# A change to a kernel

A Trainium2 kernel in Tile for eight cores. Each change is traced through the code before it is run; then its result is given, and at the end why.

## The inputs

From the reference program:

~~~python
kernel_name = 'mk_conv_preact_d1_conv_nhwc256_de0d3d'
~~~

The reference program's inputs, by name, type and shape, before any split over the cores:

~~~text
x: bfloat16 [4, 64, 64, 256]
L0_conv_coarse: bfloat16 [4, 32, 32, 256]
L0_conv_attend_w: bfloat16 [256, 256]
L0_conv_select_w: bfloat16 [256, 256]
L0_conv_offset_w: bfloat16 [512, 512]
L0_conv_om_w: bfloat16 [3, 3, 512, 216]
L0_conv_om_b: bfloat16 [216]
L0_conv_dcn_w: bfloat16 [3, 3, 256, 256]
L0_conv_dcn_b: bfloat16 [256]
~~~

## The kernel

This version passes the check below. Parts that the changes do not touch are left out, as marked.

~~~python
from contextlib import ExitStack
import ml_dtypes
import numpy as np
import concourse.bass as bass
import concourse.tile as tile
from concourse import mybir
from concourse.libnrt import (
    PhysicalAddress,
    get_dma_mask_from_physical,
    logical_to_physical_core_id,
)
BF = mybir.dt.bfloat16
F32 = mybir.dt.float32
U16 = mybir.dt.uint16
ALU = mybir.AluOpType
ACTF = mybir.ActivationFunctionType
PSUM = bass.MemoryType.PSUM
SP = mybir.EngineType.SP
POOL = mybir.EngineType.Pool
H = W = 64
C = 256
NG, NK = 8, 9
GK = NG * NK
HALF_ROWS = 32
TROWS, TCOLS = 50, 42
REACH = 8
WROWS = 24
WIN = WROWS * TCOLS
IDX_MAX = 22 * TCOLS + 40
MAGIC = 12582912.0
NBLK = 8
OMS = 216 // 8
UPC = 6 * 64 + 6 * 32
def input_shard_spec():
    b = ("core_a", "core_b")
    return {
        "x": (b, None, None, None),
        "L0_conv_coarse": (b, None, None, None),
        "L0_conv_om_w": (None, None, None, ("core_a", "core_b", "hbm")),
    }
def _consts():
    bf = ml_dtypes.bfloat16
    p = np.arange(128)
    eye = np.eye(128, dtype=np.float32)
    perm = (p[:, None] == ((p % 8) * 16 + p // 8)[None, :]).astype(np.float32)
    mats = np.concatenate([eye, -TCOLS * perm, -perm], axis=1).astype(bf)
    hx = np.zeros((32, 64), np.float32)
    for u in range(64):
        i = u // 2
        o = i - 1 if u % 2 == 0 else i + 1
        hx[i, u] += 0.75
        hx[min(max(o, 0), 31), u] += 0.25
    def up_matrix(shift, lo, hi, first):
        m = np.zeros((4, 32, 6, 64), np.float32)
        n = np.zeros((4, 32, 6, 32), np.float32)
        for j in range(6):
# ... lines 57 to 59 left out
            i = u // 2
            o = i - 1 if u % 2 == 0 else i + 1
            if lo == 0:
                o = min(max(o, 0), 31)
            for row, wt in ((i, 0.75), (o, 0.25)):
                m[row - first, :, j, :] += wt * hx
                n[row - first, :, j, :] += wt * np.eye(32, dtype=np.float32)
        return np.concatenate([m.reshape(128, 384), n.reshape(128, 192)], axis=1)
    mid = up_matrix(1 + 2 * 8, -100, 200, 8)
    ups = np.zeros((2, 2, 128, UPC), np.float32)
    ups[0, 0] = up_matrix(-3, 0, 64, 0)
    ups[1, 0] = mid
# ... lines 72 to 75 left out
    tab = np.zeros((2, 128, 20), np.float32)
    for h in range(2):
        for q in range(8):
            tab[h, :, q] = 32 * h + 4 * q + p // 32 + 1
        for s in range(2):
            tab[h, :, 8 + s] = 32 * s + p % 32 + 1
        tab[h, :, 10] = h
        tab[h, :, 11] = 1 - h
        ky = np.minimum(p // 8, 8) // 3 - 1
        for blk in range(8):
            rb, s = blk // 2, blk % 2
            start = 32 * h + 8 * rb + ky - REACH
            colbase = -1 if s == 0 else 23
            tab[h, :, 12 + blk] = IDX_MAX - ((63 - start) * TCOLS + 63 - colbase)
    grp = (p[:, None] // 8 == p[None, :] // 8).astype(np.float32) / (8.0 * H * W)
    kc = np.zeros((1, 216), np.float32)
    for ch in range(144):
        k = (ch // 2) % 9
        kc[0, ch] = (k // 3 - 1) if ch % 2 == 0 else (k % 3 - 1)
    hup = np.zeros((4, 32, 3, 2, 4, 32), np.float32)
    for kx in range(3):
# ... lines 97 to 103 left out
    for r in range(8):
        pair[r, :, r // 2 * 2 : r // 2 * 2 + 2] = 1.0
    return mats, ups, tab, grp, kc.astype(bf), pair, hup.reshape(128, 768).astype(bf)
def kernel(tc, ins, outs):
    nc = tc.nc
    V, A, P, T, S = nc.vector, nc.scalar, nc.gpsimd, nc.tensor, nc.sync
    x, coarse = ins["x"], ins["L0_conv_coarse"]
    out = outs[0]
    mats_np, ups_np, tab_np, grp_np, kc_np, pair_np, hup_np = _consts()
    mats_d = nc.inline_tensor(mats_np, name="c_mats")
    ups_d = nc.inline_tensor(ups_np, name="c_ups")
    tab_d = nc.inline_tensor(tab_np, name="c_tab")
    grp_d = nc.inline_tensor(grp_np, name="c_grp")
    pair_d = nc.inline_tensor(pair_np, name="c_pair")
    hup_d = nc.inline_tensor(hup_np, name="c_hup")
    kc_d = nc.inline_tensor(kc_np, name="c_kc")
    group = [list(range(8))]
    recv = nc.dram_tensor("recv", [4, H, W, C], BF, kind="Internal")
    iscr = [nc.dram_tensor(f"iscr{b}", [GK, 16, 32], U16, kind="Internal") for b in range(NBLK)]
    spid = S.partition_id()
    h = S.snap(spid % 2)
    with ExitStack() as top:
        const = top.enter_context(tc.tile_pool(name="const", bufs=1))
        wk = top.enter_context(tc.tile_pool(name="wk", bufs=1))
        wp3 = top.enter_context(tc.tile_pool(name="wp3", bufs=1))
        psp = top.enter_context(tc.tile_pool(name="psp", bufs=1, space=PSUM))
        mats = const.tile([128, 384], BF, name="mats")
        ident, mrow, mcol = mats[:, 0:128], mats[:, 128:256], mats[:, 256:384]
        tab = const.tile([128, 20], F32, name="tab")
        brow = const.tile([128, 216], BF, name="brow")
        ones = const.tile([128, 128], BF, name="ones")
        dcnb = const.tile([128, 2], BF, name="dcnb")
        sel = const.tile([128, 2, C], BF, name="sel")
        tabs = [
            const.tile([128, TROWS, TCOLS, 2], BF, name="tabL"),
            const.tile([128, TROWS, TCOLS, 2], BF, name="tabR"),
        ]
        Wf = const.tile([128, 2, 8, 2 * 9 * OMS], BF, name="Wf")
        Wd = const.tile([128, 9, 2, C], BF, name="Wd")
        xs = const.tile([128, 3, 2, 2, 34, 32], BF, name="xs")
        cv = const.tile([128, 2, 34, 32], BF, name="cv")
        zs = const.tile([128, 8, 8, 3, OMS], BF, name="zs")
        hup = const.tile([128, 3, 2, 128], BF, name="hup")
        fcx = const.tile([128, 16, C], BF, name="fcx")
        small = const.tile([128, 64], F32, name="small")
        def bank(name="ps"):
            return psp.tile([128, 512], F32, name=name, tag="ps", bufs=3)
        def zquad(q, later=None):
            for half in range(2):
                z = bank("z")
                n = 0
                for c in range(2):
                    for ky in range(3):
                        l = cv[:, c, 4 * q + ky : 4 * q + ky + 4, :].rearrange("p r c -> p (r c)")
                        w0 = (c * 9 + 3 * ky) * OMS
                        T.matmul(
                            z[:, 0 : 12 * OMS],
                            l,
                            Wf[:, 1, 4 * half : 4 * half + 4, w0 : w0 + 3 * OMS],
                            start=n == 0,
                            stop=n == 5,
                        )
                        n += 1
                if later is None:
                    zstore(q, half, z)
                else:
                    zlate.append((q, half, z))
        def zstore(q, half, z):
            A.copy(zs[:, q, 4 * half : 4 * half + 4].rearrange("p r k m -> p (r k m)"), z[:, 0 : 12 * OMS])
        zlate = []
        def conv_tile(b, t, om):
            rb, s = b // 2, b % 2
            o = om[:, t, 0:216]
            T.matmul(o, ones[:], brow[:], start=True, stop=False)
            for kx in range(3):
                T.matmul(o, hup[:, kx, s, :], zs[:, 2 * rb + t, :, kx, :], start=False, stop=False)
            for kt in range(2):
                for k in range(9):
                    r = 8 * rb + 4 * t + k // 3
                    l = xs[:, k % 3, kt, s, r : r + 4, :].rearrange("p r c -> p (r c)")
                    w0 = (kt * 9 + k) * OMS
                    T.matmul(o, l, Wf[:, 0, :, w0 : w0 + OMS], start=False, stop=kt == 1 and k == 8)
        def new_om():
            return psp.tile([128, 2, 256], F32, name="om", tag="om", bufs=2)
        class Prep:
            def __init__(self, b, om):
                self.b, self.om = b, om
            def coords(self):
                b, om = self.b, self.om
                rb, s = b // 2, b % 2
                u = wk.tile([128, 2, GK, 2], F32, name="u")
                uv = u[:].rearrange("p t (k g) y -> p t k g y", g=NG)
                for t in range(2):
                    q = om[:, t, 0:144].rearrange("p (g k y) -> p k g y", k=NK, y=2)
                    A.activation(uv[:, t, :, :, 0], q[:, :, :, 0], ACTF.Relu, bias=tab[:, 2 * rb + t : 2 * rb + t + 1])
                    A.activation(uv[:, t, :, :, 1], q[:, :, :, 1], ACTF.Relu, bias=tab[:, 8 + s : 9 + s])
                self.v = wk.tile([128, 2, GK, 2], F32, name="v")
                A.activation(self.v[:], u[:], ACTF.Relu, bias=small[:, 32:33], scale=-1.0)
                self.m = wk.tile([128, 2, GK], BF, name="m")
                A.activation(
                    self.m[:].rearrange("p t (k g) -> p t k g", g=NG),
                    om[:, :, 144:216].rearrange("p t (g k) -> p t k g", k=NK),
                    ACTF.Sigmoid,
                )
            def round(self):
                r = wk.tile([128, 2, GK, 2], F32, name="r")
                V.tensor_scalar(r[:], self.v[:], -0.5, MAGIC, ALU.add, ALU.add)
                self.nn = wk.tile([128, 2, 2, GK], BF, name="nn")
                A.activation(
                    self.nn[:].rearrange("p t y e -> p t e y"), r[:], ACTF.Identity, bias=small[:, 33:34]
                )
            def index(self):
                b, nn = self.b, self.nn
                ip = bank("ip")
                for t in range(2):
                    o = ip[0:GK, 0:256].rearrange("p (l h) -> p l h", h=16)[:, :, 8 * t : 8 * t + 8]
                    T.matmul(o, nn[:, t, 0], mrow, start=True, stop=False)
                    T.matmul(o, nn[:, t, 1], mcol, start=False, stop=True)
                sidx = wk.tile([GK, 16, 16], F32, name="sidx")
                A.activation(
                    sidx[:],
                    ip[0:GK, 0:256].rearrange("p (l h) -> p l h", h=16),
                    ACTF.Relu,
                    bias=tab[0:GK, 12 + b : 13 + b],
                    scale=-1.0,
                )
                self.ixt = wk.tile([GK, 16, 2, 16], U16, name="ixt")
                for y in range(2):
                    A.activation(
                        self.ixt[:, :, y], sidx[:], ACTF.Relu, bias=small[0:GK, 35 + y : 36 + y], scale=-1.0
                    )
            def index_store(self):
                S.dma_start(out=iscr[self.b][:], in_=self.ixt[:].rearrange("e l y i -> e l (y i)"))
            def index_direct(self, lo, hi):
                if lo == 0:
                    self.ix = wk.tile([128, NK, 32], U16, name="ix", bufs=2)
                for k in range(lo, hi):
                    S.dma_start(
                        out=self.ix[:, k, :], in_=self.ixt[NG * k : NG * k + NG].rearrange("g l y i -> g l (y i)")
                    )
            def index_load(self):
                b = self.b
                self.ix = wk.tile([128, NK, 32], U16, name="ix", bufs=2)
                S.dma_start(out=self.ix[:], in_=iscr[b][:].rearrange("(k g) l i -> (g l) k i", g=NG))
            def frac(self):
                self.fr = wk.tile([128, 2, 2, GK], BF, name="fr")
                nv = self.nn[:].rearrange("p t y e -> p t e y")
                V.tensor_tensor(self.fr[:].rearrange("p t y e -> p t e y"), self.v[:], nv, ALU.subtract)
            def wy0(self):
                self.wy = wk.tile([128, 2, 2, GK], BF, name="wy")
                V.tensor_tensor(self.wy[:, :, 0], self.m[:], self.fr[:, :, 0], ALU.mult)
            def wy1(self):
                V.tensor_tensor(self.wy[:, :, 1], self.m[:], self.wy[:, :, 0], ALU.subtract)
            def w40(self):
                self.w4 = wk.tile([128, 2, 2, 2, GK], BF, name="w4")
                fx = self.fr[:, :, 1].unsqueeze(2).broadcast_to([128, 2, 2, GK])
                V.tensor_tensor(self.w4[:, :, 0], self.wy[:], fx, ALU.mult)
            def w41(self):
                V.tensor_tensor(self.w4[:, :, 1], self.wy[:], self.w4[:, :, 0], ALU.subtract)
            def weights(self):
                self.frac()
                self.wy0()
                self.wy1()
                self.w40()
                self.w41()
            def weights_t(self, both=False):
                self.wT = wk.tile([GK, 2, 512, 2], BF, name="wT", bufs=2)
                for y in range(2):
                    wp = bank("wp")
                    for xx in range(2):
                        for t in range(2):
                            o = wp[0:GK].rearrange("p (n x) -> p n x", x=2)[:, 128 * t : 128 * t + 128, xx]
                            T.matmul(o, self.w4[:, t, xx, y], ident, start=True, stop=True)
                    (V.tensor_copy if both and y else A.copy)(
                        self.wT[:, y], wp[0:GK].unsqueeze(2).broadcast_to([GK, 512, 2])
                    )
        def load_x(b):
            for t in range(2):
                r = 8 * (b // 2) + 4 * t
                S.dma_start(
                    out=fcx[:, 2 * b + t, :],
                    in_=x[0, bass.ds(h * 32 + r, 4), 32 * (b % 2) : 32 * (b % 2) + 32, :],
                )
        preps = {}
        w3s = {}
        def load_w(j):
            b, k3 = j // 3, j % 3
            if b >= NBLK:
                return
            w3 = w3s[j] = wp3.tile([128, 3, 2048], BF, name="w3", bufs=3)
            wT = preps[b].wT
            for kk in range(3):
                k = 3 * k3 + kk
                S.dma_start(
                    out=w3[:, kk],
                    in_=wT[NG * k : NG * k + NG]
                    .rearrange("g y n d -> g (y n d)")
                    .unsqueeze(1)
                    .broadcast_to([NG, 16, 2048]),
                )
        with ExitStack() as st:
            sp = st.enter_context(tc.tile_pool(name="start", bufs=1))
            attw = sp.tile([128, 2, C], BF, name="attw")
            offx = sp.tile([128, 2, 512], BF, name="offx")
            offc = sp.tile([128, 2, 512], BF, name="offc")
            omw = sp.tile([128, 9, 4 * OMS], BF, name="omw")
            wmine = sp.tile([128, 2, 2 * 9 * OMS], BF, name="wmine")
            selT = sp.tile([128, 2, C], BF, name="selT")
            AT = sp.tile([128, 4, 512], BF, name="AT")
            grp = sp.tile([128, 128], F32, name="grp")
            dg = sp.tile([128, 2, 128], F32, name="dg")
            mfb = sp.tile([128, 2], BF, name="mfb")
            part = sp.tile([128, 4], F32, name="part")
            parts = sp.tile([128, 8, 4], F32, name="parts")
            picked = sp.tile([128, 4, 8], F32, name="picked")
            pair = sp.tile([128, 8], F32, name="pair")
            xo = sp.tile([128, 16, 258], BF, name="xo")
            xh = sp.tile([128, C], BF, name="xh")
            xT = sp.tile([128, 2, 34, W], BF, name="xT")
            sp.tile([128, 4600], BF, name="pad")
            cg = sp.tile([128, 9, C], BF, name="cg")
            ups = sp.tile([128, 3, UPC], BF, name="ups")
            manual = tc.manual_schedule(
                engines={mybir.EngineType.PE, mybir.EngineType.DVE, SP, mybir.EngineType.Activation, POOL}
            )
            st.enter_context(manual)
            V.memset(ones[:], 1.0)
            V.memset(brow[:], 0.0)
            V.memset(small[:, 32:33], 65.0)
            V.memset(small[:, 33:34], -MAGIC)
            V.memset(small[:, 22:24], -0.5)
            V.memset(small[:, 35:36], float(IDX_MAX))
            V.memset(small[:, 36:37], float(IDX_MAX + TCOLS))
            V.memset(xo[:, :, 0:1], 1.0)
            V.memset(xo[:, :, 257:258], 1.0)
            P.memset(xs[:, 0, :, 0, :, 0:1], 0.0)
            P.memset(xs[:, 2, :, 1, :, 31:32], 0.0)
            P.memset(tabs[0][:, :, 0, :], 0.0)
            P.memset(tabs[1][:, :, 41, :], 0.0)
            apid = A.partition_id()
            ha = A.snap(apid % 2)
            offw = ins["L0_conv_offset_w"]
            base = [(11, 0), (14, 0), (16, 1), (16, 4), (16, 7), (16, 10), (15, 13), (12, 16), (9, 19)]
            def load_coarse(g):
                mul, off = base[g]
                S.dma_start(
                    out=cg[:, g, :],
                    in_=coarse[0, bass.ds(h * mul + off, 4), :, :].rearrange("r w c -> (r w) c"),
                )
            S.dma_start(out=sel[:], in_=ins["L0_conv_select_w"].rearrange("(t p) f -> p t f", p=128))
# ... lines 354 to 356 left out
            S.dma_start(out=offc[:], in_=offw[256:512, :].rearrange("(p t) f -> p t f", t=2))
            A.dma_start(out=ups[:], in_=ups_d[bass.ds(ha, 1), :, :].rearrange("o p (v n) -> (o p) v n", v=3))
            A.activation(small[:, 34:35], small[:, 32:33], ACTF.Sigmoid)
            load_coarse(1)
            load_coarse(2)
# ... lines 362 to 366 left out
            A.dma_start(out=attw[:], in_=ins["L0_conv_attend_w"].rearrange("(t p) f -> p t f", p=128))
            A.dma_start(out=tab[:], in_=tab_d[bass.ds(ha, 1), :, :].rearrange("o p c -> (o p) c"))
            A.dma_start(out=hup[:], in_=hup_d[:, :].rearrange("p (k s c) -> p k s c", k=3, s=2))
            A.dma_start(out=pair[:], in_=pair_d[bass.ds(apid, 1), :, :].rearrange("o p c -> (o p) c"))
# ... lines 371 to 385 left out
            with tc.collective(replica_groups=group, shared_outs=[Wf[:], parts[:]], sems=3) as wcc:
# ... lines 387 to 415 left out
                def table(g):
                    v = {1: 1, 6: 2}.get(g, 0)
                    nr = 6 if g < 8 else 2
                    r0 = 6 * g
                    msk = tab[:, 10:11] if g == 0 else tab[:, 11:12] if g >= 7 else None
                    for c in range(2):
                        ps = bank()
                        T.matmul(ps[:, 0 : nr * 64], cg[:, g, c:C:2], ups[:, v, 0 : nr * 64], start=True, stop=True)
                        psv = ps[:, 0 : nr * 64].rearrange("p (r w) -> p r w", w=W)
                        o = tabs[0][:, r0 : r0 + nr, 1:42, c]
                        i = psv[:, :, 0:41]
                        if msk is None:
                            A.copy(o, i)
                        else:
                            A.activation(o, i, ACTF.Copy, scale=msk)
                        o = tabs[1][:, r0 : r0 + nr, 0:41, c]
                        i = psv[:, :, 23:64]
                        if msk is None:
                            V.tensor_copy(o, i)
                        else:
                            V.tensor_scalar(o, i, msk, None, ALU.mult)
                def vertical(g):
                    v = {1: 1, 6: 2}.get(g, 0)
                    r0 = 6 * g - 8
                    lo = max(-r0, 0)
                    ps = bank()
                    for c in range(2):
                        T.matmul(ps[:, 192 * c : 192 * c + 192], cg[:, g, c:C:2], ups[:, v, 384:UPC], start=True, stop=True)
                    (A.copy if g % 2 else V.tensor_copy)(
                        cv[:, :, r0 + lo : r0 + 6, :],
                        ps[:, 0:384].rearrange("p (t r w) -> p t r w", t=2, w=32)[:, :, lo:6, :],
                    )
                vertical(1)
                vertical(2)
                gram = [psp.tile([128, 512], F32, name=f"gram{c}", tag="dp", bufs=2) for c in range(2)]
                def stats(t, i, first, last):
                    T.matmul(gram[0][:, 0:129], t[:, i, 1:129], t[:, i, 0:129], start=first, stop=last)
                    T.matmul(gram[1][:, 0:129], t[:, i, 129:257], t[:, i, 129:258], start=first, stop=last)
# ... lines 454 to 485 left out
            for half in (1, 0):
                wcc.wait_inc(wcc.sems[half], 16, acquire=[Wf[:, half]])
            wcc.wait_inc(wcc.sems[2], 16, acquire=[parts[:]])
            table(0)
            om0, om1 = new_om(), new_om()
# ... lines 491 to 499 left out
            pst = psp.tile([128, 2, C], F32, name="pst", tag="f", bufs=1).rearrange("p t c -> p (t c)")
# ... lines 501 to 518 left out
            def normalized(s, lo, hi, engs):
                for c in range(2):
                    for kx in (1, 0, 2):
                        a = 32 * s + kx - 1
                        a0, a1 = max(a, 0), min(a + 32, 64)
                        o = xs[:, kx, c, s, lo:hi, a0 - a : a1 - a]
                        i = xT[:, c, lo:hi, a0:a1]
                        if engs[c] is A:
                            A.activation(o, i, ACTF.Identity, bias=nb[:, c : c + 1], scale=sc[:, c : c + 1])
                        else:
                            engs[c].tensor_scalar(o, i, sc[:, c : c + 1], nb[:, c : c + 1], ALU.mult, ALU.add)
                if lo == 0 or hi == 34:
                    row, msk = (0, 10) if lo == 0 else (33, 11)
                    hv = xs[:, :, :, s, row, :].rearrange("p a b w -> p (a b) w")
                    engs[1 if engs[1] is P else 0].tensor_scalar(hv, hv, tab[:, msk : msk + 1], None, ALU.mult)
            normalized(0, 0, 10, (V, A))
            for q in zlate:
                zstore(*q)
            table(1)
            conv_tile(0, 0, om0)
            table(2)
            table(3)
            conv_tile(0, 1, om0)
            table(4)
            normalized(1, 0, 10, (V, V))
# ... lines 544 to 548 left out
            normalized(0, 10, 34, (V, P))
            p0.coords()
            p0.round()
            conv_tile(1, 0, om1)
            p0.index()
            p0.index_direct(0, 3)
            p0.weights()
            p0.weights_t(True)
            load_w(0)
            p0.index_direct(3, 9)
            load_w(1)
            load_w(2)
            table(5)
            table(6)
            conv_tile(1, 1, om1)
            normalized(1, 10, 34, (V, P))
            V.tensor_copy(small[:, 24:26], dcnb[:])
            p1.coords()
            table(7)
            table(8)
            for g in (3, 4, 5, 6):
                vertical(g)
            p1.round()
            p1.index()
            p1.index_store()
            p1.index_load()
            zquad(2)
        with ExitStack() as st:
            gp = st.enter_context(tc.tile_pool(name="gp", bufs=1, reuse_waits="tile"))
            def gather(b, k3):
                rb, s = b // 2, b % 2
                words = tabs[s][:].rearrange("p r c e -> p (r c e)").bitcast(F32)
                g3 = gp.tile([128, 3, 2048], BF, name="g3", bufs=3)
                for kk in range(3):
                    k = 3 * k3 + kk
                    r0 = (8 * rb + k // 3) * TCOLS
                    P.indirect_copy(
                        g3[:, kk].bitcast(F32).rearrange("p (n e) -> p n e", e=2),
                        words[:, r0 : r0 + WIN].rearrange("p (n e) -> p n e", e=2),
                        preps[b].ix[:, k, :],
                        True,
                    )
                return g3
            def blend_taps(g3, w3):
                s3 = gp.tile([128, 3, 1024], BF, name="s3", bufs=3)
                for kk in range(3):
                    V.tensor_tensor(g3[:, kk], g3[:, kk], w3[:, kk], ALU.mult)
                    V.tensor_tensor(s3[:, kk], g3[:, kk, 0:1024], g3[:, kk, 1024:2048], ALU.add)
                return s3
            def blend(g3, w3, xsum, between=None, between2=None):
                V.tensor_tensor(g3[:], g3[:], w3[:], ALU.mult)
                if between:
                    between()
                s3 = gp.tile([128, 3, 1024], BF, name="s3", bufs=3)
                if xsum:
                    V.tensor_tensor(g3[:, :, 0:1024], g3[:, :, 0:1024], g3[:, :, 1024:2048], ALU.add)
                    if between2:
                        between2()
                    gv = g3[:, :, 0:1024].rearrange("p k (n x e) -> p k n x e", x=2, e=2)
                    o = s3[:, :, 0:512].rearrange("p k (n e) -> p k n e", e=2)
                    V.tensor_tensor(o, gv[:, :, :, 0], gv[:, :, :, 1], ALU.add)
                else:
                    V.tensor_tensor(s3[:], g3[:, :, 0:1024], g3[:, :, 1024:2048], ALU.add)
                return s3
            def dcn(dp, s3, k3, xsum):
                n = 1 if xsum else 2
                for kk in range(3):
                    for e in range(2):
                        for half in range(2):
                            for xx in range(n):
                                T.matmul(
                                    dp[:, half, :],
                                    Wd[:, 3 * k3 + kk, e, half * 128 : half * 128 + 128],
                                    s3[:, kk, 2 * xx + e : 512 * n : 2 * n],
                                    start=(k3 + kk + e + half + xx == 0),
                                    stop=(k3 == 2 and kk == 2 and e == 1 and half == 1 and xx == n - 1),
                                )
            def base(b):
                rb, s = b // 2, b % 2
                f = psp.tile([128, 2, C], F32, name="f", tag="f", bufs=1)
                for t in range(2):
                    r = 8 * rb + 4 * t + 1
                    for c in range(2):
                        l = xs[:, 1, c, s, r : r + 4, :].rearrange("p r c -> p (r c)")
                        T.matmul(f[:, t], l, sel[:, c, :], start=t + c == 0, stop=False)
                    T.matmul(f[:, t], ident, fcx[:, 2 * b + t, :], start=False, stop=False)
                return f
            def finish(b, f, rr):
                for t in range(2):
                    for half in range(2):
                        T.matmul(
                            f[:, t, half * 128 : half * 128 + 128],
                            rr[:, half, 128 * t : 128 * t + 128],
                            ident,
                            start=False,
                            stop=t + half == 2,
                        )
                A.copy(fcx[:, 2 * b : 2 * b + 2], f[:])
            def rect(bi, h0, b):
                rb, s = b // 2, b % 2
                return recv[
                    bi, 32 * h0 + 8 * rb : 32 * h0 + 8 * rb + 8, 32 * s : 32 * s + 32, :
                ].rearrange("(t r) w c -> r w t c", t=2)
            def rows_of(dram, b):
                rb, s = b // 2, b % 2
                return dram[:].rearrange("b (h r) w c -> (b h) r w c", h=2)[1:8, 8 * rb : 8 * rb + 8, 32 * s : 32 * s + 32, :]
            def send(cc, j, blocks, late=()):
                for arm in tc.SwitchCoreId([POOL], n=128):
                    me = arm.logical % 8
                    root = arm.logical - me
                    if me == 0:
                        if j == 0:
                            cc.wait_entry_barrier(synchronizes=[recv[:]])
                        total = sum(
                            bin(get_dma_mask_from_physical(logical_to_physical_core_id(root + q), arm.pa.phys)).count("1")
                            for q in range(1, 8)
                        )
                        if blocks:
                            cc.wait_inc(cc.sems[j], total * len(blocks), acquire=[rows_of(recv, b) for b in blocks])
                        for b in late:
                            P.dma_start(out=rows_of(out, b), in_=rows_of(recv, b))
                        continue
                    phys = logical_to_physical_core_id(root)
                    pa = PhysicalAddress.from_phys(phys)
                    mask = get_dma_mask_from_physical(arm.pa.phys, phys)
                    for b in blocks:
                        cc.remote_dma(
                            rect(me // 2, me % 2, b),
                            fcx[:, 2 * b : 2 * b + 2, :],
                            remote_sem=cc.sems[j],
                            pid=pa.pnc,
                            routing_id=pa.rid,
                            dma_engine_mask=mask,
                        )
                for b in blocks:
                    for t in range(2):
                        r = 8 * (b // 2) + 4 * t
                        S.dma_start(out=out[0, r : r + 4, 32 * (b % 2) : 32 * (b % 2) + 32, :], in_=fcx[:, 2 * b + t, :])
            sends = {b: ([b - 1], [b - 2] if b > 1 else []) for b in range(1, 7)}
            sends[7] = ([6], [5, 6])
            engines = {mybir.EngineType.PE, mybir.EngineType.DVE, SP, mybir.EngineType.Activation, POOL}
            with tc.collective(replica_groups=group, shared_outs=[recv[:]], sems=8) as cc:
                with tc.manual_schedule(engines=engines):
                    om = new_om()
                    conv_tile(2, 0, om)
                    zquad(3)
                    last = None
                    load_x(0)
                    nsent = 0
                    for b in range(NBLK):
                        dp = psp.tile([128, 2, C], F32, name="dp", tag="dp", bufs=2)
                        nxt = None
                        prv = preps.get(b + 1)
                        xsum = (False, b < NBLK - 2, False)
                        if b + 2 < NBLK:
                            conv_tile(b + 2, 1, om)
                            nxt = preps[b + 2] = Prep(b + 2, om)
                            nxt.coords()
                        g3 = gather(b, 0)
                        if b == 0:
                            s3 = blend_taps(g3, w3s[0])
                            p1.frac()
                            p1.wy0()
                            p1.wy1()
                            p1.w40()
                        else:
                            s3 = blend(g3, w3s[3 * b], xsum[0], prv.w40 if prv else None)
                        if b + 1 < NBLK:
                            load_x(b + 1)
                        if prv:
                            prv.w41()
                        if last:
                            finish(*last)
                        if prv:
                            prv.weights_t()
                        load_w(3 * b + 3)
                        dcn(dp, s3, 0, xsum[0])
                        g3 = gather(b, 1)
                        s3 = blend(g3, w3s[3 * b + 1], xsum[1], None, nxt.round if nxt else None)
                        load_w(3 * b + 4)
                        dcn(dp, s3, 1, xsum[1])
                        if b + 4 < 8:
                            zquad(b + 4)
                        if nxt:
                            nxt.index()
                            nxt.index_store()
                        if b + 3 < NBLK:
                            om = new_om()
                            conv_tile(b + 3, 0, om)
                        f = base(b)
                        g3 = gather(b, 2)
                        if b in sends:
                            send(cc, nsent, *sends[b])
                            nsent += 1
                        if b == NBLK - 1:
                            s3 = blend_taps(g3, w3s[3 * b + 2])
                        else:
                            s3 = blend(g3, w3s[3 * b + 2], xsum[2], nxt.frac if nxt else None)
                        load_w(3 * b + 5)
                        if nxt:
                            nxt.index_load()
                            nxt.wy0()
                            nxt.wy1()
                        dcn(dp, s3, 2, xsum[2])
                        rr = wk.tile([128, 2, C], BF, name="rr", bufs=2)
                        for half in range(2):
                            A.activation(rr[:, half], dp[:, half], ACTF.Relu, bias=small[:, 24 + half : 25 + half])
                        last = (b, f, rr)
                    finish(*last)
                    send(cc, nsent, [7], [7])
~~~

## The check

Each version is built for the chip and then run in the instruction-level simulator with its race detector on. The run must end, and the outputs must be finite and agree with the reference within bounds. A version can fail by a data race, a semaphore race, a deadlock, NaN or inf, wrong values, a read of memory that it has not written, or a refusal by the build. The simulator fills memory that was never written with NaN and refuses most reads of bytes that still belong to an earlier tile. Tile gives a tile its slot at its first write; tiles of one tag take their slots in the order in which the code first writes them, while other ready work may be reordered; a deadlock over slots is found when the kernel is built.

## Change 1, to the kernel above

~~~diff
--- before.py
+++ after.py
@@ -27,6 +27,8 @@
 WROWS = 24
 WIN = WROWS * TCOLS
 IDX_MAX = 22 * TCOLS + 40
+FCOLS = 66
+FMAX = 64 * FCOLS + 64
 MAGIC = 12582912.0
 NBLK = 8
 OMS = 216 // 8
@@ -119,6 +121,7 @@
     kc_d = nc.inline_tensor(kc_np, name="c_kc")
     group = [list(range(8))]
     recv = nc.dram_tensor("recv", [4, H, W, C], BF, kind="Internal")
+    recv_far = nc.dram_tensor("recv_far", [4, H, W, C], BF, kind="Internal")
     iscr = [nc.dram_tensor(f"iscr{b}", [GK, 16, 32], U16, kind="Internal") for b in range(NBLK)]
     spid = S.partition_id()
     h = S.snap(spid % 2)
@@ -146,6 +149,11 @@
         hup = const.tile([128, 3, 2, 128], BF, name="hup")
         fcx = const.tile([128, 16, C], BF, name="fcx")
         small = const.tile([128, 64], F32, name="small")
+        reach = const.tile([128, 2 * NBLK], F32, name="reach")
+        reachs = const.tile([128, 8, 1], F32, name="reachs")
+        reach1 = const.tile([128, 1], F32, name="reach1")
+        far = const.tile([128, 1], BF, name="far")
+        farn = const.tile([128, 1], mybir.dt.int32, name="farn")
         def bank(name="ps"):
             return psp.tile([128, 512], F32, name=name, tag="ps", bufs=3)
         def zquad(q, later=None):
@@ -186,8 +194,19 @@
         def new_om():
             return psp.tile([128, 2, 256], F32, name="om", tag="om", bufs=2)
         class Prep:
-            def __init__(self, b, om):
-                self.b, self.om = b, om
+            def __init__(self, b, om, whole=None):
+                self.b, self.om, self.whole = b, om, whole
+            def farthest(self):
+                for i in range(2):
+                    past = wk.tile([128, 2, 144], BF, name="past")
+                    A.activation(
+                        past[:],
+                        self.om[:, :, 0:144],
+                        ACTF.Relu,
+                        bias=small[:, 40:41],
+                        scale=1.0 - 2 * i,
+                        accum_out=reach[:, 2 * self.b + i : 2 * self.b + i + 1],
+                    )
             def coords(self):
                 b, om = self.b, self.om
                 rb, s = b // 2, b % 2
@@ -213,24 +232,27 @@
                     self.nn[:].rearrange("p t y e -> p t e y"), r[:], ACTF.Identity, bias=small[:, 33:34]
                 )
             def index(self):
-                b, nn = self.b, self.nn
+                b, nn, row = self.b, self.nn, mrow
+                origin, top = tab[0:GK, 12 + b : 13 + b], 35
+                if self.whole is not None:
+                    row, origin, top = self.whole, small[0:GK, 39:40], 37
                 ip = bank("ip")
                 for t in range(2):
                     o = ip[0:GK, 0:256].rearrange("p (l h) -> p l h", h=16)[:, :, 8 * t : 8 * t + 8]
-                    T.matmul(o, nn[:, t, 0], mrow, start=True, stop=False)
+                    T.matmul(o, nn[:, t, 0], row, start=True, stop=False)
                     T.matmul(o, nn[:, t, 1], mcol, start=False, stop=True)
                 sidx = wk.tile([GK, 16, 16], F32, name="sidx")
                 A.activation(
                     sidx[:],
                     ip[0:GK, 0:256].rearrange("p (l h) -> p l h", h=16),
                     ACTF.Relu,
-                    bias=tab[0:GK, 12 + b : 13 + b],
+                    bias=origin,
                     scale=-1.0,
                 )
                 self.ixt = wk.tile([GK, 16, 2, 16], U16, name="ixt")
                 for y in range(2):
                     A.activation(
-                        self.ixt[:, :, y], sidx[:], ACTF.Relu, bias=small[0:GK, 35 + y : 36 + y], scale=-1.0
+                        self.ixt[:, :, y], sidx[:], ACTF.Relu, bias=small[0:GK, top + y : top + y + 1], scale=-1.0
                     )
             def index_store(self):
                 S.dma_start(out=iscr[self.b][:], in_=self.ixt[:].rearrange("e l y i -> e l (y i)"))
@@ -331,6 +353,7 @@
             V.memset(brow[:], 0.0)
             V.memset(small[:, 32:33], 65.0)
             V.memset(small[:, 33:34], -MAGIC)
+            V.memset(small[:, 40:41], 1.0 - REACH)
             V.memset(small[:, 22:24], -0.5)
             V.memset(small[:, 35:36], float(IDX_MAX))
             V.memset(small[:, 36:37], float(IDX_MAX + TCOLS))
@@ -560,6 +583,7 @@
             load_w(2)
             table(5)
             table(6)
+            p0.farthest()
             conv_tile(1, 1, om1)
             normalized(1, 10, 34, (V, P))
             V.tensor_copy(small[:, 24:26], dcnb[:])
@@ -572,25 +596,30 @@
             p1.index()
             p1.index_store()
             p1.index_load()
+            p1.farthest()
             zquad(2)
         with ExitStack() as st:
             gp = st.enter_context(tc.tile_pool(name="gp", bufs=1, reuse_waits="tile"))
-            def gather(b, k3):
+            depth = 3
+            def gather(b, k3, whole=None):
                 rb, s = b // 2, b % 2
-                words = tabs[s][:].rearrange("p r c e -> p (r c e)").bitcast(F32)
-                g3 = gp.tile([128, 3, 2048], BF, name="g3", bufs=3)
+                g3 = gp.tile([128, 3, 2048], BF, name="g3", bufs=depth)
                 for kk in range(3):
                     k = 3 * k3 + kk
-                    r0 = (8 * rb + k // 3) * TCOLS
+                    if whole is None:
+                        r0 = (8 * rb + k // 3) * TCOLS
+                        words = tabs[s][:].rearrange("p r c e -> p (r c e)").bitcast(F32)[:, r0 : r0 + WIN]
+                    else:
+                        words = whole[:].rearrange("p r c e -> p (r c e)").bitcast(F32)
                     P.indirect_copy(
                         g3[:, kk].bitcast(F32).rearrange("p (n e) -> p n e", e=2),
-                        words[:, r0 : r0 + WIN].rearrange("p (n e) -> p n e", e=2),
+                        words.rearrange("p (n e) -> p n e", e=2),
                         preps[b].ix[:, k, :],
                         True,
                     )
                 return g3
             def blend_taps(g3, w3):
-                s3 = gp.tile([128, 3, 1024], BF, name="s3", bufs=3)
+                s3 = gp.tile([128, 3, 1024], BF, name="s3", bufs=depth)
                 for kk in range(3):
                     V.tensor_tensor(g3[:, kk], g3[:, kk], w3[:, kk], ALU.mult)
                     V.tensor_tensor(s3[:, kk], g3[:, kk, 0:1024], g3[:, kk, 1024:2048], ALU.add)
@@ -599,7 +628,7 @@
                 V.tensor_tensor(g3[:], g3[:], w3[:], ALU.mult)
                 if between:
                     between()
-                s3 = gp.tile([128, 3, 1024], BF, name="s3", bufs=3)
+                s3 = gp.tile([128, 3, 1024], BF, name="s3", bufs=depth)
                 if xsum:
                     V.tensor_tensor(g3[:, :, 0:1024], g3[:, :, 0:1024], g3[:, :, 1024:2048], ALU.add)
                     if between2:
@@ -623,6 +652,11 @@
                                     start=(k3 + kk + e + half + xx == 0),
                                     stop=(k3 == 2 and kk == 2 and e == 1 and half == 1 and xx == n - 1),
                                 )
+            def relu(dp):
+                rr = wk.tile([128, 2, C], BF, name="rr", bufs=2)
+                for half in range(2):
+                    A.activation(rr[:, half], dp[:, half], ACTF.Relu, bias=small[:, 24 + half : 25 + half])
+                return rr
             def base(b):
                 rb, s = b // 2, b % 2
                 f = psp.tile([128, 2, C], F32, name="f", tag="f", bufs=1)
@@ -644,15 +678,15 @@
                             stop=t + half == 2,
                         )
                 A.copy(fcx[:, 2 * b : 2 * b + 2], f[:])
-            def rect(bi, h0, b):
+            def rect(dram, bi, h0, b):
                 rb, s = b // 2, b % 2
-                return recv[
+                return dram[
                     bi, 32 * h0 + 8 * rb : 32 * h0 + 8 * rb + 8, 32 * s : 32 * s + 32, :
                 ].rearrange("(t r) w c -> r w t c", t=2)
             def rows_of(dram, b):
                 rb, s = b // 2, b % 2
                 return dram[:].rearrange("b (h r) w c -> (b h) r w c", h=2)[1:8, 8 * rb : 8 * rb + 8, 32 * s : 32 * s + 32, :]
-            def send(cc, j, blocks, late=()):
+            def send(cc, j, blocks, late=(), recv=recv):
                 for arm in tc.SwitchCoreId([POOL], n=128):
                     me = arm.logical % 8
                     root = arm.logical - me
@@ -673,7 +707,7 @@
                     mask = get_dma_mask_from_physical(arm.pa.phys, phys)
                     for b in blocks:
                         cc.remote_dma(
-                            rect(me // 2, me % 2, b),
+                            rect(recv, me // 2, me % 2, b),
                             fcx[:, 2 * b : 2 * b + 2, :],
                             remote_sem=cc.sems[j],
                             pid=pa.pnc,
@@ -687,7 +721,7 @@
             sends = {b: ([b - 1], [b - 2] if b > 1 else []) for b in range(1, 7)}
             sends[7] = ([6], [5, 6])
             engines = {mybir.EngineType.PE, mybir.EngineType.DVE, SP, mybir.EngineType.Activation, POOL}
-            with tc.collective(replica_groups=group, shared_outs=[recv[:]], sems=8) as cc:
+            with tc.collective(replica_groups=group, shared_outs=[recv[:], reachs[:]], sems=9) as cc:
                 with tc.manual_schedule(engines=engines):
                     om = new_om()
                     conv_tile(2, 0, om)
@@ -723,6 +757,8 @@
                             prv.weights_t()
                         load_w(3 * b + 3)
                         dcn(dp, s3, 0, xsum[0])
+                        if nxt:
+                            nxt.farthest()
                         g3 = gather(b, 1)
                         s3 = blend(g3, w3s[3 * b + 1], xsum[1], None, nxt.round if nxt else None)
                         load_w(3 * b + 4)
@@ -740,6 +776,11 @@
                         if b in sends:
                             send(cc, nsent, *sends[b])
                             nsent += 1
+                        if b == 6:
+                            V.tensor_reduce(reach1[:], reach[:], axis=mybir.AxisListType.X, op=ALU.max)
+                            cc.remote_dma_broadcast_einops(
+                                reachs[:], reach1[:], remote_sem=cc.sems[8], repeat="R p f -> S p R f"
+                            )
                         if b == NBLK - 1:
                             s3 = blend_taps(g3, w3s[3 * b + 2])
                         else:
@@ -750,9 +791,61 @@
                             nxt.wy0()
                             nxt.wy1()
                         dcn(dp, s3, 2, xsum[2])
-                        rr = wk.tile([128, 2, C], BF, name="rr", bufs=2)
-                        for half in range(2):
-                            A.activation(rr[:, half], dp[:, half], ACTF.Relu, bias=small[:, 24 + half : 25 + half])
-                        last = (b, f, rr)
+                        last = (b, f, relu(dp))
                     finish(*last)
                     send(cc, nsent, [7], [7])
+                    cc.wait_inc(cc.sems[8], 16, acquire=[reachs[:]])
+                    V.tensor_reduce(reach1[:], reachs[:].rearrange("p r o -> p (r o)"), axis=mybir.AxisListType.X, op=ALU.max)
+                    V.tensor_scalar(far[:], reach1[:], 0.0, None, ALU.is_gt)
+                    ps = bank()
+                    T.matmul(ps[:, 0:1], ones[:], far[:], start=True, stop=True)
+                    A.copy(farn[:], ps[:, 0:1])
+        with ExitStack() as st:
+            gp = st.enter_context(tc.tile_pool(name="far", bufs=1))
+            depth = 1
+            anyfar = nc.values_load(farn[0:1, 0:1], min_val=0, max_val=128)
+            with tc.If(anyfar > 0):
+                rowf = gp.tile([128, 128], BF, name="rowf")
+                tabw = gp.tile([128, FCOLS, FCOLS, 2], BF, name="tabw")
+                cgw = gp.tile([128, 12, C], BF, name="cgw")
+                upw = gp.tile([128, 3, 384], BF, name="upw")
+                V.tensor_scalar(rowf[:], mrow, FCOLS / TCOLS, None, ALU.mult)
+                V.memset(small[:, 39:40], 0.0)
+                V.memset(small[:, 37:38], float(FMAX))
+                V.memset(small[:, 38:39], float(FMAX + FCOLS))
+                V.memset(tabw[:, :, 0:66:65, :], 0.0)
+                for v, hh in ((0, 0), (1, 0), (2, 1)):
+                    S.dma_start(out=upw[:, v], in_=ups_d[hh, :, v * UPC : v * UPC + 384])
+                firsts = [0] + list(range(1, 29, 3)) + [28]
+                for g, f0 in enumerate(firsts):
+                    S.dma_start(out=cgw[:, g], in_=coarse[0, f0 : f0 + 4, :, :].rearrange("r w c -> (r w) c"))
+                    v = {0: 1, 11: 2}.get(g, 0)
+                    j0, j1, r0 = {0: (2, 6, 0), 11: (4, 6, 64)}.get(g, (0, 6, 2 * f0 + 2))
+                    for c in range(2):
+                        ps = bank()
+                        T.matmul(ps[:, 0:384], cgw[:, g, c:C:2], upw[:, v], start=True, stop=True)
+                        V.tensor_copy(
+                            tabw[:, r0 : r0 + j1 - j0, 1:65, c],
+                            ps[:, 64 * j0 : 64 * j1].rearrange("p (r w) -> p r w", w=W),
+                        )
+                for b in range(NBLK):
+                    om = new_om()
+                    conv_tile(b, 0, om)
+                    conv_tile(b, 1, om)
+                    p = preps[b] = Prep(b, om, rowf[:])
+                    p.coords()
+                    p.round()
+                    p.index()
+                    p.index_store()
+                    p.index_load()
+                    p.weights()
+                    p.weights_t()
+                    load_x(b)
+                    f = base(b)
+                    dp = psp.tile([128, 2, C], F32, name="dp", tag="dp", bufs=2)
+                    for k3 in range(3):
+                        load_w(3 * b + k3)
+                        dcn(dp, blend(gather(b, k3, tabw), w3s[3 * b + k3], False), k3, False)
+                    finish(b, f, relu(dp))
+                with tc.collective(replica_groups=group, shared_outs=[recv_far[:]], sems=1) as cc:
+                    send(cc, 0, list(range(NBLK)), list(range(NBLK)), recv_far)
~~~

### Trace

**Step 1. Hunks in order.**
- Constants: `FCOLS` = 66, `FMAX` = 64·66+64 = 4288.
- New DRAM tensor `recv_far`.
- New `const` tiles: `reach` [128,16] F32, `reachs` [128,8,1] F32, `reach1` [128,1], `far` BF16, `farn` int32.
- `Prep` gains `whole` and `farthest`, with new `wk` tag `past` and accumulator output into `reach`.
- `index` chooses `row`, `origin`, `top`; the default values are the old ones.
- `small[:, 40:41]` is set to -7.
- `p0.farthest()`, `p1.farthest()`, `nxt.farthest()` are inserted.
- `gather` takes `whole`; `depth` replaces 3.
- `relu`, `rect(dram, ...)`, `send(..., recv=recv)` are refactored.
- The second collective shares `reachs` too, with 9 semaphores; a broadcast is issued at b = 6.
- The tail waits on `sems[8]`, reduces, and makes a count in `farn`.
- A new `tc.If(anyfar > 0)` recomputes everything from a full table, with a third collective.

**Step 2. Are all columns of `reach` written before `V.tensor_reduce(reach1[:], reach[:], ...)`?** `farthest` writes columns 2b and 2b+1. p0 writes 0, 1; p1 writes 2, 3. In the loop `nxt` exists while b+2 < 8: b = 0 writes 4, 5; b = 3 writes 10, 11; b = 5 writes 14, 15. The reduction is at b = 6. All 16 columns exist, and the read depends on those writes. No NaN from here.

**Step 3. Are the operands of `farthest` legal?** The input is PSUM `om[:, :, 0:144]`, two runs within one 2 KiB tile. The output is BF16 in SBUF; the accumulator output is F32, so it is not low precision. The bias `small[:, 40:41]` is memset at the start. The Trainium skill's activation-table page says the accumulator adds the fp32 results along the free dimension, independent of the function. Relu terms are non-negative, so the sum is positive exactly when some value of `om[:, :, 0:144]` exceeds 7 in magnitude.

**Step 4. Does the later reader of `om` upset slots?** Tag `om` has two banks. om0 is reused by the tile for block 2, first written by `conv_tile(2, 0, om)`, after `p0.farthest()` in the code. om1 is reused in trip 0 by block 3; `p1.farthest()` precedes it. In trip b, `nxt.farthest()` comes before the `new_om()` for b+3, whose slot is that of b+1, read out in trip b-1. No instruction waits for one behind it on its own engine. `past` has one slot, written twice by the same engine in order. Closed.

**Step 5. Space.** Printed tiles, 32-byte padding. `const` is 95040 + 192 = 95232. `wk` is 20064 + 576 = 20640. `w3` is 36864. The sum is 152736. The start pool's printed tiles, pad included, come to 50784; `gp` in the main phase is 3·12288 + 3·6144 = 55296. The larger total is 208032. The limit is about 208 KiB, leaving about 4,800. Tiles in left-out lines, if there are any, cannot be counted, but the growth is only 768 bytes. The far pool is 256 + 17424 (padded 17440) + 6144 + 2304 + 12288 + 6144 = 44576, below 55296. PSUM tags stay at 3+2+2+1 = 8 banks.

**Step 6. Semaphores.** `sends` uses j = 0..6 for b = 1..7, and the last call uses 7. `sems[8]` is only for the broadcast, so no other increment meets its wait. The count 16 matches `wcc.wait_inc(wcc.sems[2], 16, acquire=[parts[:]])`, for another tile with eight slots; the sending line of that one is left out, so the count cannot be confirmed in full.

**Step 7. Can Pool hang?** At b = 6 the root waits in `send` for block 5 of its peers. Each peer sends that block before its own broadcast and does not wait for the root's broadcast there. After the last `send`, every core waits for `sems[8]`; all broadcasts precede it. No cycle in the traffic. The explicit `wait_entry_barrier(synchronizes=[recv[:]])` names only `recv`, while `reachs` is also shared. `reachs` has no earlier local accessor, being a fresh `const` tile, so an early remote write has nothing to collide with. How the builder treats the broadcast outside an arm after that call is not shown.

**Step 8. Is `reach1` overwritten while the broadcast still reads it?** The final `V.tensor_reduce(reach1[:], reachs...)` writes the broadcast's source. `wait_inc` shows arrivals at this core, not that copies to slower peers have been read. Safety needs the write-after-read dependency between the broadcast and VectorE. `reach1` is an ordinary Tile tile and appears as an operand, so access history orders the write after the broadcast's source read. This is the thinnest edge; it rests on source completion being tracked.

**Step 9. Count.** `far` is 0 or 1, exact in BF16. The ones matmul gives at most 128 in `ps[:, 0:1]`, with `start=True`. ScalarE reads PSUM and writes int32 to SBUF. `values_load` has bounds 0..128. The max is over the same eight contributions, although partition by partition, and the matmul then sums partitions; all cores obtain one decision, so no core enters the third collective alone.

**Step 10. The far branch, if taken.** `firsts` is 0, then 1, 4, ..., 28, then 28: 12 entries, fitting `cgw`. Rows are 0–3, then 4–9, ..., 58–63, then 64–65: all 66. Columns 0 and 65 are memset by `0:66:65`, and 1–64 are copied. Index: n lies in 0..64, so 66·64+64 = 4288 = `FMAX`; the second index start is at most 4354, and two words end at 4355 of 4356. `rowf` holds -66, exact in BF16. `zs` has all quads: the start, 2, 3, and 4..7. The matrices in `up_matrix` are partly left out.

**Step 11. Slots in the far branch.** `g3` and `s3` have one slot each; `blend` finishes g3 before the next `gather`, and `dcn` finishes s3. `f` is released by `finish`'s copy before the next `base`. `w3` holds three per block. First writes follow code order, and each holder's last reader precedes the next writer. `fcx` reload after sends, and `out` rewritten, are tracked accesses.

**Step 12. Names.** `depth` and `gp` are looked up at call time, so the second pool is used. `top` in `index` is local. `recv=recv` binds the outer tensor, and `rect` and `rows_of` receive the parameter. `relu` is unchanged work.

**Step 13. Weighing.** On ordinary offsets the main result is unaltered and the branch is skipped, though it must still build; a collective and core switch inside an `If` are the main build doubt. The riskiest access is the rewrite of `reach1`, closed by the tracked operand `reach1[:]` of the broadcast. No printed line forces a failure; the forecast is a pass.

Verdict before the run: it passes the check (chance of passing: 62 in 100).

### Result

The version passed the check.

## Why change 1 passed

A near version deadlocked:

~~~text
concourse.bass_interp.DeadlockException: Deadlock detected!
Tile om_756 (needed by I-757, InstMatmult from kernel.py::185) is waiting for a slot of tag 'om' (without tag= or offset=, a tile's tag is its name) of pool 'psp' (bufs=2); all of that tag's slots are held by om_387, om_388.
Tile g3_1127 (needed by I-1128, InstIndirectCopy from kernel.py::612) is waiting for a slot of tag 'g3' (without tag= or offset=, a tile's tag is its name) of pool 'gp' (bufs=3); all of that tag's slots are held by g3_1065, g3_903, g3_988.
If the tiles on a line above must be live at the same time, raise bufs= for their tag or give some of them another tag.
[cut]
~~~

From that version to this one:

~~~diff
--- before.py
+++ after.py
@@ -584,4 +584,5 @@
             table(5)
             table(6)
+            p0.farthest()
             conv_tile(1, 1, om1)
             normalized(1, 10, 34, (V, P))
@@ -596,4 +597,5 @@
             p1.index_store()
             p1.index_load()
+            p1.farthest()
             zquad(2)
         with ExitStack() as st:
@@ -740,6 +742,4 @@
                         if b == 0:
                             s3 = blend_taps(g3, w3s[0])
-                            p0.farthest()
-                            p1.farthest()
                             p1.frac()
                             p1.wy0()
~~~

The riskiest point is the new reader of the offset tiles, `farthest`. Tag `om` has `bufs=2`, so block 2's tile needs a slot from om0 or om1 before `conv_tile(2, 0, om)` can write. This version places `p0.farthest()` before `conv_tile(1, 1, om1)` and `p1.farthest()` before `zquad(2)`. Both last reads therefore precede block 2's coordinate work on ScalarE.

In the near version both calls came after `nxt.coords()` in trip 0. On ScalarE, `coords` for block 2 needs the om tile that TensorE fills. That fill needs a slot, and `p0.farthest()` and `p1.farthest()`, queued behind `coords`, still held them. The message says the same: om_756, needed by a matmul, waits while om_387 and om_388 hold every slot. Those two are om0 and om1: `om0, om1 = new_om(), new_om()` makes two tiles in a row, and block 2's is the next tile of the tag in the printed code.

The g3 wait is likely a consequence. In trip 0 the middle `blend` runs `nxt.round`, which reads the v that `coords` never makes. That is why g3_903 stays held: the last add of that `blend` reads it behind `nxt.round` on VectorE.

The deciding rule comes from the message and the code: a slot is freed only after its tile's last reader, and each engine under `manual_schedule` keeps code order. It is a build-time cycle, so nothing reached a chip.

The trace in hindsight. The forecast was right. Step 4 decided it: it names the order of `p0.farthest()` and `p1.farthest()` against the next writers of `om`.

Step 7 is false in "the root waits in `send` for block 5 of its peers": at b = 6 `wait_inc` only announces the count, and Pool's `late` copy reads block 4. Its "every core waits for `sems[8]`" is loose but holds: `wait_inc` itself stops no engine, and on every core the `V.tensor_reduce` that reads `reachs` waits for the count. Its no-cycle finding stands.

Step 6's doubt over 16 closes: eight senders add 2 each. The byte sums in step 5 recount correctly.

Step 10 rests on left-out lines for the start's `zs` quads and `up_matrix`; what the values that step 3 tests stand for rests on the unseen fill of `brow`. The pass settles that the `If` with a collective builds. Whether the far branch ran is not shown.

To carry over. When a change adds a late reader of a PSUM tile in a rotating tag, check that its place in its engine's order precedes any instruction that depends on the next tile needing that slot.
